# A change to a kernel

A Trainium2 kernel in raw Bass. Each change is traced through the code before it is run; then its result is given, and at the end why.

## The inputs

From the reference program:

~~~python
kernel_name = 'mk_rec_standalone_d1_rec_r8_b08e5a'
~~~

The reference program's inputs, by name, type and shape:

~~~text
r_dense_inputs: float32 [2048, 13]
r_sparse_inputs: int32 [2048, 26]
L0_rec_tables: float32 [26, 12500, 32]
L0_rec_w_z: float32 [26, 32, 256]
L0_rec_w_p: float32 [26, 26, 256]
L0_rec_l_b: float32 [256]
L0_rec_W1: float32 [269, 128]
L0_rec_b1: float32 [128]
L0_rec_Wf: float32 [128, 1]
L0_rec_bf: float32 [1]
~~~

## The kernel

This version passes the check below.

~~~python
from contextlib import ExitStack
import concourse.bass as bass
from concourse import mybir
F32 = mybir.dt.float32
I32 = mybir.dt.int32
U32 = mybir.dt.uint32
ALU = mybir.AluOpType
ACT = mybir.ActivationFunctionType
AX = mybir.AxisListType
P = 128
Q = 32
BANK = 512
DMA = 16
GROUPS = 4
FINE = [(0, 4), (4, 6), (6, 8), (8, 10), (10, 12)] + [(f, f + 1) for f in range(12, 26)]
UNITS = [[(0, 4), (4, 8), (8, 12), (12, 14), (14, 16)] + [(f, f + 1) for f in range(16, 26)]] * (GROUPS - 1) + [FINE]
STAGES = [[(0, 4), (4, 8), (8, 10), (10, 12), (12, 13), (13, 14)] + [(f, f + 1) for f in range(14, 26)]] * (GROUPS - 1) + [FINE]
PAIRS = 351
def pnn_kernel(nc, dense, sparse, tables, w_z, w_low, w_high, l_b, W1, b1, Wf, bf, out):
    BATCH, NF = sparse.shape
    ND = dense.shape[1]
    _, VOCAB, E = tables.shape
    NP, H = w_low.shape
    H1 = W1.shape[1]
    TILES = BATCH // P
    PER = P // E
    CH = (NF + PER - 1) // PER
    LAST = NF - PER * (CH - 1)
    HALVES = H // P
    QUADS = P // Q
    K = BANK // P
    ROUNDS = TILES // K
    FIRST_TILES = K
    FIRST_FIELDS = 2
    NU = len(UNITS[0])
    NS = len(STAGES[0])
    ALL_STAGES = sum(len(stages) for stages in STAGES)
    MOVED = CH - 1
    BLOCKS = 3
    PLACES = 3
    BLOCK = PLACES * Q
    LATE = LAST * E
    EARLY = NP - (P - LATE)
    TAIL = BLOCKS
    MOVES = [(0, 4), (4, MOVED), (MOVED, CH)]
    NM = len(MOVES)
    SP_MOVE = 1
    PAIR_MOVES = [(0, 2), (2, 3), (TAIL, TAIL + 1)]
    NPM = len(PAIR_MOVES)
    COPIES = 4
    LAST_NS = len(STAGES[ROUNDS - 1])
    POOL_STAGE = LAST_NS - 2
    HALF = K // 2
    PART = BANK // 2
    PRODS = 4
    def pairs_before(g):
        return g * (g + 1) // 2
    def stage_pairs(r, s):
        first, end = STAGES[r][s]
        return pairs_before(end) - pairs_before(first)
    def chunk_fields(j):
        return LAST if j == CH - 1 else PER
    def chunk_rows(j):
        return E * chunk_fields(j)
    def unit_of(r, f):
        return next(u for u, (first, end) in enumerate(UNITS[r]) if first <= f < end)
    def move_of(j):
        return next(m for m, (first, end) in enumerate(MOVES) if first <= j < end)
    def pair_move_of(c):
        return next(m for m, (first, end) in enumerate(PAIR_MOVES) if first <= c < end)
    def block_rows(c):
        return min(EARLY - BLOCK * c, BLOCK) if c < TAIL else P
    def stage_of(r, f):
        return next(s for s, (first, end) in enumerate(STAGES[r]) if first <= f < end)
    NPAIRS = pairs_before(NF)
    MOST = max(stage_pairs(r, s) for r in range(ROUNDS) for s in range(len(STAGES[r])))
    assert E == Q and PER == QUADS and BATCH % (P * K) == 0 and ND <= Q and H1 == P
    assert NPAIRS == NP == PAIRS and BLOCK * (BLOCKS - 1) < EARLY <= BLOCK * BLOCKS and LATE == 2 * Q
    assert ROUNDS == GROUPS and all(UNITS[r][-1][1] == STAGES[r][-1][1] == NF for r in range(ROUNDS))
    table_rows = tables.rearrange("f v e -> (f v) e")
    with ExitStack() as ctx:
        def sb(name, shape, dt=F32):
            return ctx.enter_context(nc.sbuf_tensor(name, shape, dt))
        def ps(name, shape):
            return ctx.enter_context(nc.psum_tensor(name, shape, F32))
        def sem(name):
            return ctx.enter_context(nc.semaphore(name))
        raw = sb("raw", [P, TILES, NF], I32)
        wrap = sb("wrap", [P, TILES, NF])
        bounded = sb("bounded", [P, TILES, NF])
        field_start = sb("field_start", [P, NF], I32)
        which = sb("which", [P, TILES, NF], U32)
        ident = sb("ident", [P, P])
        dense_in = sb("dense_in", [P, TILES, Q])
        dense_T = sb("dense_T", [ND, ROUNDS, QUADS, K, Q])
        wz = sb("wz", [P, MOVED, H])
        w_pair = sb("w_pair", [P, TAIL + 1, H])
        w_back = sb("w_back", [P, TAIL + 1, H])
        w1 = sb("w1", [P, HALVES, H1])
        w1_dense = sb("w1_dense", [ND, H1])
        wf = sb("wf", [H1, 1])
        lb_col = sb("lb_col", [P, HALVES])
        b1_col = sb("b1_col", [H1, 1])
        bf_one = sb("bf_one", [1, 1])
        rows = sb("rows", [P, 2, NF, K, E])
        rows_T = sb("rows_T", [P, CH, PER, K, Q])
        field_rows = sb("field_rows", [P, MOVED, QUADS, K, Q])
        prod = sb("prod", [P, PRODS, K * MOST * E])
        pairs = sb("pairs", [P, K, NP])
        pairs_T = sb("pairs_T", [P, TAIL + 1, K, PLACES, Q])
        pair_rows = sb("pair_rows", [P, TAIL + 1, QUADS, K, Q])
        hidden0 = sb("hidden0", [P, HALVES, BANK])
        hidden1 = sb("hidden1", [H1, BANK])
        scores = sb("scores", [1, BATCH])
        ps_copy = ps("ps_copy", [P, COPIES, PER, K, E])
        ps_h0 = ps("ps_h0", [P, HALVES, BANK])
        ps_h1 = ps("ps_h1", [P, BANK])
        ps_end = ps("ps_end", [P, BANK])
        raw_in = sem("raw_in")
        rest_in = sem("rest_in")
        dense_loaded = sem("dense_loaded")
        wz_in = sem("wz_in")
        w_pair_in = sem("w_pair_in")
        mlp_in = sem("mlp_in")
        start_made = sem("start_made")
        ident_zero = sem("ident_zero")
        ident_made = sem("ident_made")
        wrap_made = sem("wrap_made")
        bounded_made = sem("bounded_made")
        which_made = sem("which_made")
        dense_zeroed = sem("dense_zeroed")
        w_pair_made = sem("w_pair_made")
        dense_turned = sem("dense_turned")
        dense_made = sem("dense_made")
        landed = [[sem(f"landed_{r}_{u}") for u in range(len(UNITS[r]))] for r in range(ROUNDS)]
        copied = sem("copied")
        multiplied = sem("multiplied")
        summed = sem("summed")
        pool_multiplied = sem("pool_multiplied")
        pool_added = sem("pool_added")
        pool_summed = sem("pool_summed")
        rows_moved = sem("rows_moved")
        last_rows_moved = sem("last_rows_moved")
        rows_turned = sem("rows_turned")
        rows_laid = sem("rows_laid")
        pairs_turned = sem("pairs_turned")
        pairs_laid = sem("pairs_laid")
        tail_turned = sem("tail_turned")
        lz_summed = sem("lz_summed")
        lp_summed = sem("lp_summed")
        hidden0_made = sem("hidden0_made")
        half_summed = sem("half_summed")
        half_made = sem("half_made")
        part_made = sem("part_made")
        h1_summed = sem("h1_summed")
        hidden1_made = sem("hidden1_made")
        logit_made = sem("logit_made")
        scored = sem("scored")
        stored = sem("stored")
        MLP_LOADS = 6
        PAIR_END = [BLOCK * PAIR_MOVES[0][1], BLOCK * PAIR_MOVES[1][1], NP]
        FIELD_END = [next(g for g in range(NF) if pairs_before(g + 1) >= end) for end in PAIR_END]
        def ps_copy_bank(c):
            return ps_copy[:, c, :, :, :].rearrange("p f k e -> p (f k e)")
        def products(r, s):
            return prod[:, (NS * r + s) % PRODS, 0:K * stage_pairs(r, s) * E].rearrange("p (k n e) -> p k n e", k=K, e=E)
        block = ctx.enter_context(nc.Block())
        @block.sync
        def _(sp):
            indices = sparse.rearrange("(p t) f -> p t f", t=TILES)
            sp.dma_start(raw[:, 0:FIRST_TILES, :], indices[:, 0:FIRST_TILES, :]).then_inc(raw_in, DMA)
            sp.dma_start(raw[:, FIRST_TILES:, :], indices[:, FIRST_TILES:, :]).then_inc(rest_in, DMA)
            sp.wait_ge(dense_zeroed, 1)
            sp.dma_start(dense_in[:, :, 0:ND], dense.rearrange("(p t) d -> p t d", t=TILES)).then_inc(dense_loaded, DMA)
            wz_rows = w_z.rearrange("f e h -> (f e) h")
            sp.dma_start(wz[:, :, :], wz_rows[0:MOVED * P, :].rearrange("(j p) h -> p j h", p=P)).then_inc(wz_in, DMA)
            sp.dma_start(w_pair[0:LATE, TAIL, :], wz_rows[MOVED * P:, :]).then_inc(wz_in, DMA)
            for w, w_dram in ((w_pair, w_low), (w_back, w_high)):
                sp.dma_start(w[0:BLOCK, 0:BLOCKS, :], w_dram[0:BLOCK * BLOCKS, :].rearrange("(c p) h -> p c h", p=BLOCK))\
                    .then_inc(w_pair_in, DMA)
                sp.dma_start(w[LATE:P, TAIL, :], w_dram[EARLY:NP, :]).then_inc(w_pair_in, DMA)
            sp.dma_start(w1[:, :, :], W1[0:H, :].rearrange("(c p) n -> p c n", p=P)).then_inc(mlp_in, DMA)
            sp.dma_start(w1_dense[:, :], W1[H:H + ND, :]).then_inc(mlp_in, DMA)
            sp.dma_start(wf[:, :], Wf[:, :]).then_inc(mlp_in, DMA)
            with nc.allow_non_contiguous_dma(reason="bias columns, a few hundred values"):
                sp.dma_start(lb_col[:, :], l_b.rearrange("(c p) -> p c", p=P)).then_inc(mlp_in, DMA)
                sp.dma_start(b1_col[:, :], b1.rearrange("(p o) -> p o", o=1)).then_inc(mlp_in, DMA)
            sp.dma_start(bf_one[:, :], bf.rearrange("(p o) -> p o", o=1)).then_inc(mlp_in, DMA)
            r = ROUNDS - 1
            first, end = MOVES[SP_MOVE]
            sp.wait_ge(rows_turned, CH * r + end)
            sp.wait_ge(lz_summed, MOVED * (r - 1) + end)
            for q in range(QUADS):
                for u in range(PER):
                    sp.dma_start(field_rows[Q * u:Q * (u + 1), first:end, q, :, :].rearrange("p c k b -> p c (k b)"),
                                 rows_T[Q * q:Q * (q + 1), first:end, u, :, :].rearrange("p c k b -> p c (k b)"))\
                        .then_inc(rows_moved, DMA)
            sp.wait_ge(rows_turned, CH * (r + 1))
            sp.wait_ge(lp_summed, (TAIL + 1) * r)
            for q in range(QUADS // 2):
                for u in range(LAST):
                    sp.dma_start(pair_rows[Q * u:Q * (u + 1), TAIL, q, :, :].rearrange("p k b -> p (k b)"),
                                 rows_T[Q * q:Q * (q + 1), MOVED, u, :, :].rearrange("p k b -> p (k b)"))\
                        .then_inc(last_rows_moved, DMA)
            sp.wait_ge(scored, ROUNDS + 1)
            sp.dma_start(out.rearrange("b o -> o b"), scores[:, :]).then_inc(stored, DMA)
            sp.wait_ge(stored, DMA)
        @block.gpsimd
        def _(pool):
            nc.gpsimd.iota(field_start[:, :], pattern=[[VOCAB, NF]], base=0, channel_multiplier=0)\
                .then_inc(start_made, 1)
            nc.gpsimd.memset(ident[:, :], 0.0).then_inc(ident_zero, 1)
            pool.wait_ge(ident_zero, 1)
            nc.gpsimd.affine_select(out=ident[:, :], in_=ident[:, :], compare_op=ALU.not_equal, fill=1.0, base=0,
                                    pattern=[[-1, P]], channel_multiplier=1).then_inc(ident_made, 1)
            for r in range(ROUNDS):
                if r == 1:
                    pool.wait_ge(which_made, 3)
                if r >= 2:
                    pool.wait_ge(multiplied, NS * (r - 1))
                    pool.wait_ge(rows_turned, CH * (r - 1))
                for f in range(NF):
                    if r == 0 and f == 0:
                        pool.wait_ge(which_made, 1)
                    if r == 0 and f == FIRST_FIELDS:
                        pool.wait_ge(which_made, 2)
                    for k in range(K):
                        t = K * r + k
                        nc.gpsimd.indirect_dma_start(
                            rows[:, r % 2, f, k, :], None, table_rows,
                            bass.IndirectOffsetOnAxis(ap=which[:, t, f:f + 1], axis=0),
                        ).then_inc(landed[r][unit_of(r, f)], DMA)
            r = ROUNDS - 1
            for s in range(POOL_STAGE, LAST_NS):
                low = 0 if s == POOL_STAGE else HALF
                n = NS * r + s
                first, end = STAGES[r][s]
                pool.wait_ge(landed[r][unit_of(r, end - 1)], DMA * K)
                pool.wait_ge(summed, n - PRODS + 1)
                for g in range(first, end):
                    at = pairs_before(g) - pairs_before(first)
                    own = rows[:, r % 2, g, low:K, :].rearrange("p k (o e) -> p k o e", o=1)
                    ins = nc.gpsimd.tensor_tensor(products(r, s)[:, low:K, at:at + g + 1, :],
                                                  own.broadcast_to([P, K - low, g + 1, E]),
                                                  rows[:, r % 2, 0:g + 1, low:K, :].rearrange("p f k e -> p k f e"), ALU.mult)
                ins.then_inc(pool_multiplied, 1)
            part = products(r, LAST_NS - 1)[:, HALF:K, :, :]
            for added, wide in enumerate((E // 2, E // 4, E // 8, E // 16)):
                if added:
                    pool.wait_ge(pool_added, added)
                else:
                    pool.wait_ge(pool_multiplied, LAST_NS - POOL_STAGE)
                nc.gpsimd.tensor_tensor(part[:, :, :, 0:wide], part[:, :, :, 0:wide], part[:, :, :, wide:2 * wide],
                                        ALU.add).then_inc(pool_added, 1)
            pool.wait_ge(pool_added, 4)
            nc.gpsimd.tensor_tensor(pairs[:, HALF:K, pairs_before(NF - 1):].rearrange("p k (n o) -> p k n o", o=1),
                                    part[:, :, :, 0:1], part[:, :, :, 1:2], ALU.add).then_inc(pool_summed, 1)
        @block.vector
        def _(dve):
            def indices(n, first, end, first_field, end_field):
                part = (slice(None), slice(first, end), slice(first_field, end_field))
                nc.vector.tensor_scalar(wrap[part], raw[part], 0.0, float(VOCAB), ALU.is_lt, ALU.mult)\
                    .then_inc(wrap_made, 1)
                dve.wait_ge(wrap_made, n)
                nc.vector.scalar_tensor_tensor(out=bounded[part], in0=raw[part], scalar=float(VOCAB - 1),
                                               in1=wrap[part], op0=ALU.min, op1=ALU.add).then_inc(bounded_made, 1)
                dve.wait_ge(bounded_made, n)
                starts = field_start[:, first_field:end_field].rearrange("p (o f) -> p o f", o=1)\
                    .broadcast_to([P, end - first, end_field - first_field])
                nc.vector.scalar_tensor_tensor(out=which[part], in0=bounded[part], scalar=0.0, in1=starts,
                                               op0=ALU.max, op1=ALU.add).then_inc(which_made, 1)
            def multiply(r, s):
                n = NS * r + s
                first, end = STAGES[r][s]
                skipped = 1 if r == ROUNDS - 1 and s > POOL_STAGE else 0
                dve.wait_ge(copied, NU * r + unit_of(r, end - 1) + 1 - skipped)
                if n >= PRODS:
                    dve.wait_ge(summed, n - PRODS + 1)
                tiles = HALF if skipped else K
                for g in range(first, end):
                    u = unit_of(r, g)
                    own = ps_copy[:, (NU * r + u) % COPIES, g - UNITS[r][u][0], 0:tiles, :].rearrange("p k (o e) -> p k o e", o=1)
                    at = pairs_before(g) - pairs_before(first)
                    ins = nc.vector.tensor_tensor(products(r, s)[:, 0:tiles, at:at + g + 1, :],
                                                  own.broadcast_to([P, tiles, g + 1, E]),
                                                  rows[:, r % 2, 0:g + 1, 0:tiles, :].rearrange("p f k e -> p k f e"), ALU.mult)
                ins.then_inc(multiplied, 1)
            def add_up(r, s):
                n = NS * r + s
                first, end = (pairs_before(g) for g in STAGES[r][s])
                tiles = K
                if r == ROUNDS - 1 and s == POOL_STAGE:
                    dve.wait_ge(pool_multiplied, 1)
                elif r == ROUNDS - 1 and s > POOL_STAGE:
                    dve.wait_ge(multiplied, n)
                    tiles = HALF
                else:
                    dve.wait_ge(multiplied, n + 1)
                if r and s == 0:
                    dve.wait_ge(pairs_turned, NPM * r)
                    dve.wait_ge(tail_turned, r)
                nc.vector.tensor_reduce(pairs[:, 0:tiles, first:end], products(r, s)[:, 0:tiles, :, :], AX.X, ALU.add)\
                    .then_inc(summed, 1)
            def turn_rows(r, j):
                n = chunk_fields(j)
                for u in range(unit_of(r, PER * j), unit_of(r, PER * j + n - 1) + 1):
                    first, end = UNITS[r][u]
                    dve.wait_ge(landed[r][u], DMA * K * (end - first))
                if r:
                    dve.wait_ge(rows_laid, NM * (r - 1) + move_of(j) + 1)
                nc.vector.transpose(rows_T[:, j, 0:n, :, :].rearrange("p f k b -> p (f k b)"),
                                    rows[:, r % 2, PER * j:PER * j + n, :, :].rearrange("p f k e -> p (f k e)"))\
                    .then_inc(rows_turned, 1)
            def turn_pairs(r, m):
                first, end = PAIR_MOVES[m]
                dve.wait_ge(summed, NS * r + stage_of(r, FIELD_END[m]) + 1)
                if r == ROUNDS - 1 and m == NPM - 1:
                    dve.wait_ge(pool_summed, 1)
                if r:
                    dve.wait_ge(pairs_laid, NPM * (r - 1) + m + 1)
                if first < TAIL:
                    nc.vector.transpose(pairs_T[:, first:end, :, :, :].rearrange("p c k u b -> p k c (u b)"),
                                        pairs[:, :, BLOCK * first:BLOCK * end].rearrange("p k (c x) -> p k c x", x=BLOCK))\
                        .then_inc(pairs_turned, 1)
                else:
                    nc.vector.transpose(pairs_T[:, TAIL, :, 0:LAST, :].rearrange("p k u b -> p k (u b)"),
                                        pairs[:, :, EARLY:NP]).then_inc(pairs_turned, 1)
            def lay_tail(r):
                if r:
                    dve.wait_ge(lp_summed, (TAIL + 1) * r)
                for u in range(LAST):
                    for q in range(QUADS // 2):
                        ins = nc.vector.transpose(pair_rows[LATE + Q * u:LATE + Q * (u + 1), TAIL, q, :, :],
                                                  pairs[Q * q:Q * (q + 1), :, EARLY + Q * u:EARLY + Q * (u + 1)])
                ins.then_inc(tail_turned, 1)
            def make_hidden0_half(r):
                dve.wait_ge(half_summed, HALVES)
                nc.vector.tensor_scalar(hidden0[:, 1, :], ps_h0[:, 1, :], lb_col[:, 1:2], 0.0, ALU.add, ALU.max)\
                    .then_inc(half_made, 1)
            def make_hidden1_part():
                dve.wait_ge(h1_summed, ROUNDS + 1)
                dve.wait_ge(logit_made, ROUNDS - 1)
                nc.vector.tensor_scalar(hidden1[:, PART:], ps_end[:, 0:PART], b1_col[:, 0:1], 0.0, ALU.add, ALU.max)\
                    .then_inc(part_made, 1)
            dve.wait_ge(raw_in, DMA)
            dve.wait_ge(start_made, 1)
            indices(1, 0, FIRST_TILES, 0, FIRST_FIELDS)
            indices(2, 0, FIRST_TILES, FIRST_FIELDS, NF)
            nc.vector.memset(dense_in[:, :, :], 0.0).then_inc(dense_zeroed, 1)
            dve.wait_ge(rest_in, DMA)
            indices(3, FIRST_TILES, TILES, 0, NF)
            dve.wait_ge(dense_turned, 1)
            for u in range(K):
                ins = nc.vector.tensor_scalar(dense_T[:, :, :, u, :],
                                              ps_end[Q * u:Q * u + ND, :].rearrange("d (r q b) -> d r q b", q=QUADS, b=Q),
                                              0.0, None, ALU.max)
            ins.then_inc(dense_made, 1)
            dve.wait_ge(w_pair_in, 4 * DMA)
            nc.vector.tensor_tensor(w_pair[0:BLOCK, 0:BLOCKS, :], w_pair[0:BLOCK, 0:BLOCKS, :],
                                    w_back[0:BLOCK, 0:BLOCKS, :], ALU.add)
            nc.vector.tensor_tensor(w_pair[LATE:P, TAIL, :], w_pair[LATE:P, TAIL, :], w_back[LATE:P, TAIL, :], ALU.add)\
                .then_inc(w_pair_made, 1)
            for r in range(ROUNDS):
                for s in range(len(STAGES[r]) + 1):
                    if s < len(STAGES[r]):
                        for j in range(CH):
                            if s == stage_of(r, UNITS[r][unit_of(r, PER * j + chunk_fields(j) - 1)][0]):
                                turn_rows(r, j)
                        if r < ROUNDS - 1 or s != POOL_STAGE:
                            multiply(r, s)
                    if s:
                        add_up(r, s - 1)
                        for m in range(NPM):
                            if stage_of(r, FIELD_END[m]) == s - 1:
                                turn_pairs(r, m)
                lay_tail(r)
            make_hidden0_half(ROUNDS - 1)
            make_hidden1_part()
        @block.scalar
        def _(act):
            def copy_fields(r, u):
                first, end = UNITS[r][u]
                n = NU * r + u - COPIES
                if n >= 0:
                    before = r if u >= COPIES else r - 1
                    last = UNITS[before][n - NU * before][1] - 1
                    act.wait_ge(multiplied, NS * before + stage_of(before, last) + 1)
                act.wait_ge(landed[r][u], DMA * K * (end - first))
                nc.scalar.copy(ps_copy[:, (NU * r + u) % COPIES, 0:end - first, :, :],
                               rows[:, r % 2, first:end, :, :]).then_inc(copied, 1)
            def lay_rows(r, m, q):
                first, end = MOVES[m]
                if q == 0:
                    act.wait_ge(rows_turned, CH * r + end)
                    if r:
                        act.wait_ge(lz_summed, MOVED * (r - 1) + end)
                for u in range(PER):
                    ins = nc.scalar.copy(field_rows[Q * u:Q * (u + 1), first:end, q, :, :],
                                         rows_T[Q * q:Q * (q + 1), first:end, u, :, :])
                if q == QUADS - 1:
                    ins.then_inc(rows_laid, 1)
            def lay_last_rows(r):
                act.wait_ge(rows_turned, CH * (r + 1))
                if r:
                    act.wait_ge(lp_summed, (TAIL + 1) * r)
                for q in range(QUADS // 2 if r == ROUNDS - 1 else 0, QUADS):
                    for u in range(LAST):
                        ins = nc.scalar.copy(pair_rows[Q * u:Q * (u + 1), TAIL, q, :, :],
                                             rows_T[Q * q:Q * (q + 1), MOVED, u, :, :])
                ins.then_inc(rows_laid, 1)
            def lay_pairs(r, m, u):
                first, end = PAIR_MOVES[m]
                if u == 0:
                    act.wait_ge(pairs_turned, NPM * r + m + 1)
                    if r:
                        act.wait_ge(lp_summed, (TAIL + 1) * (r - 1) + end)
                for q in range(QUADS):
                    ins = nc.scalar.copy(pair_rows[Q * u:Q * (u + 1), first:end, q, :, :],
                                         pairs_T[Q * q:Q * (q + 1), first:end, :, u, :])
                if u == PLACES - 1:
                    ins.then_inc(pairs_laid, 1)
            def lay_last_pairs(r):
                act.wait_ge(pairs_turned, NPM * (r + 1))
                for u in range(LAST):
                    for q in range(QUADS // 2, QUADS):
                        ins = nc.scalar.copy(pair_rows[LATE + Q * u:LATE + Q * (u + 1), TAIL, q, :, :],
                                             pairs_T[Q * q:Q * (q + 1), TAIL, :, u, :])
                ins.then_inc(pairs_laid, 1)
            def make_hidden0(r):
                if r == 0:
                    act.wait_ge(mlp_in, DMA * MLP_LOADS)
                else:
                    act.wait_ge(h1_summed, r)
                if r < ROUNDS - 1:
                    act.wait_ge(lp_summed, (TAIL + 1) * (r + 1))
                else:
                    act.wait_ge(half_summed, 1)
                for h in range(HALVES if r < ROUNDS - 1 else 1):
                    nc.scalar.activation(hidden0[:, h, :], ps_h0[:, h, :], ACT.Relu, bias=lb_col[:, h:h + 1])\
                        .then_inc(hidden0_made, 1)
            def make_hidden1(r):
                act.wait_ge(h1_summed, r + 1)
                if r:
                    act.wait_ge(logit_made, r)
                columns = slice(0, PART if r == ROUNDS - 1 else BANK)
                nc.scalar.activation(hidden1[:, columns], ps_h1[:, columns], ACT.Relu, bias=b1_col[:, 0:1])\
                    .then_inc(hidden1_made, 1)
            def make_scores(r):
                act.wait_ge(logit_made, r + 1)
                places = scores[:, :].rearrange("o (q b t) -> o q t b", q=QUADS, t=TILES)[:, :, K * r:K * (r + 1), :]
                nc.scalar.activation(places, ps_end[0:1, :].rearrange("o (q t b) -> o q t b", q=QUADS, b=Q), ACT.Sigmoid,
                                     bias=bf_one[:, 0:1]).then_inc(scored, 1)
            def make_scores_part(p):
                act.wait_ge(logit_made, ROUNDS + p)
                half = QUADS // 2
                places = scores[:, :].rearrange("o (q b t) -> o q t b", q=QUADS, t=TILES)\
                    [:, half * p:half * (p + 1), K * (ROUNDS - 1):, :]
                nc.scalar.activation(places, ps_copy_bank(p)[0:1, 0:PART].rearrange("o (q t b) -> o q t b", q=half, b=Q), ACT.Sigmoid,
                                     bias=bf_one[:, 0:1]).then_inc(scored, 1)
            for r in range(ROUNDS - 1):
                for u, (first, end) in enumerate(UNITS[r]):
                    copy_fields(r, u)
                    if r and first == 0:
                        lay_last_pairs(r - 1)
                        make_hidden0(r - 1)
                    if r and first == 4:
                        make_hidden1(r - 1)
                    if r and first == 8:
                        make_scores(r - 1)
                    if first in (14, 16, 17, 18):
                        lay_rows(r, 0, (14, 16, 17, 18).index(first))
                    if 20 <= first < 23:
                        lay_pairs(r, 0, first - 20)
                    if first == 23:
                        lay_rows(r, SP_MOVE, 0)
                    if first == 24:
                        lay_rows(r, SP_MOVE, 1)
                for q in range(2, QUADS):
                    lay_rows(r, SP_MOVE, q)
                for u in range(PLACES):
                    lay_pairs(r, 1, u)
                lay_last_rows(r)
            r = ROUNDS - 1
            for u, (first, end) in enumerate(UNITS[r]):
                if u != POOL_STAGE:
                    copy_fields(r, u)
                if first == 0:
                    lay_last_pairs(r - 1)
                    make_hidden0(r - 1)
                if first == 4:
                    make_hidden1(r - 1)
                if first == 8:
                    make_scores(r - 1)
                if 15 <= first < 19:
                    lay_rows(r, 0, first - 15)
                if 22 <= first < 24:
                    lay_pairs(r, 0, first - 22)
                if first == 24:
                    lay_pairs(r, 0, PLACES - 1)
            for u in range(PLACES):
                lay_pairs(r, 1, u)
            lay_last_rows(r)
            lay_last_pairs(ROUNDS - 1)
            make_hidden0(ROUNDS - 1)
            make_hidden1(ROUNDS - 1)
            for p in range(HALVES):
                make_scores_part(p)
        @block.tensor
        def _(pe):
            pe.wait_ge(ident_made, 1)
            pe.wait_ge(dense_loaded, DMA)
            for g in range(TILES // QUADS):
                ins = nc.tensor.transpose(ps_end[:, g * P:(g + 1) * P],
                                          dense_in[:, QUADS * g:QUADS * (g + 1), :].rearrange("p t d -> p (t d)"),
                                          ident[:, :])
            ins.then_inc(dense_turned, 1)
            pe.wait_ge(dense_made, 1)
            def sum_lz(r, j):
                if r == 0 and j == 0:
                    pe.wait_ge(wz_in, DMA * 2)
                if r and j == 0:
                    pe.wait_ge(hidden0_made, HALVES * r)
                if r == ROUNDS - 1 and move_of(j) == SP_MOVE:
                    pe.wait_ge(rows_moved, DMA * QUADS * PER)
                else:
                    pe.wait_ge(rows_laid, NM * r + move_of(j) + 1)
                for h in range(HALVES):
                    ins = nc.tensor.matmul(ps_h0[:, h, :], wz[:, j, h * P:(h + 1) * P],
                                           field_rows[:, j, :, :, :].rearrange("p q t b -> p (q t b)"),
                                           start=(j == 0), stop=False)
                ins.then_inc(lz_summed, 1)
            def sum_lp(r, c):
                if r == 0 and c == 0:
                    pe.wait_ge(w_pair_made, 1)
                pe.wait_ge(pairs_laid, NPM * r + pair_move_of(c) + 1)
                if c == TAIL:
                    pe.wait_ge(rows_laid, NM * (r + 1) - (1 if r == ROUNDS - 1 else 0))
                    if r == ROUNDS - 1:
                        pe.wait_ge(last_rows_moved, DMA * QUADS // 2 * LAST)
                    pe.wait_ge(tail_turned, r + 1)
                n = block_rows(c)
                for h in range(HALVES):
                    ins = nc.tensor.matmul(ps_h0[:, h, :], w_pair[0:n, c, h * P:(h + 1) * P],
                                           pair_rows[0:n, c, :, :, :].rearrange("p q t b -> p (q t b)"),
                                           start=False, stop=(c == TAIL))
                    if r == ROUNDS - 1 and c == TAIL:
                        ins.then_inc(half_summed, 1)
                if r < ROUNDS - 1 or c < TAIL:
                    ins.then_inc(lp_summed, 1)
            def sum_dense(r):
                if r == 0:
                    pe.wait_ge(mlp_in, DMA * MLP_LOADS)
                else:
                    pe.wait_ge(hidden1_made, r)
                columns = dense_T[:, r, :, :, :].rearrange("d q t b -> d (q t b)")
                if r < ROUNDS - 1:
                    nc.tensor.matmul(ps_h1[:, :], w1_dense[:, :], columns, start=True, stop=False)
                else:
                    pe.wait_ge(scored, r)
                    nc.tensor.matmul(ps_h1[:, 0:PART], w1_dense[:, :], columns[:, 0:PART], start=True, stop=False)
                    nc.tensor.matmul(ps_end[:, 0:PART], w1_dense[:, :], columns[:, PART:], start=True, stop=False)
            def sum_h1(r):
                for h in range(HALVES):
                    pe.wait_ge(hidden0_made, HALVES * r + h + 1)
                    ins = nc.tensor.matmul(ps_h1[:, :], w1[:, h, :], hidden0[:, h, :], start=False, stop=(h == HALVES - 1))
                ins.then_inc(h1_summed, 1)
            def sum_h1_parts():
                for h in range(HALVES):
                    if h:
                        pe.wait_ge(half_made, 1)
                    else:
                        pe.wait_ge(hidden0_made, HALVES * (ROUNDS - 1) + 1)
                    for p in range(HALVES):
                        bank = ps_end if p else ps_h1
                        ins = nc.tensor.matmul(bank[:, 0:PART], w1[:, h, :], hidden0[:, h, PART * p:PART * (p + 1)],
                                               start=False, stop=(h == HALVES - 1))
                        if h == HALVES - 1:
                            ins.then_inc(h1_summed, 1)
            def sum_logit_part(p):
                if p:
                    pe.wait_ge(part_made, 1)
                else:
                    pe.wait_ge(hidden1_made, ROUNDS)
                    pe.wait_ge(multiplied, ALL_STAGES - 1)
                nc.tensor.matmul(ps_copy_bank(p)[0:1, 0:PART], wf[:, :], hidden1[:, PART * p:PART * (p + 1)], start=True, stop=True)\
                    .then_inc(logit_made, 1)
            def sum_logit(r):
                pe.wait_ge(hidden1_made, r + 1)
                if r:
                    pe.wait_ge(scored, r)
                nc.tensor.matmul(ps_end[0:1, :], wf[:, :], hidden1[:, :], start=True, stop=True).then_inc(logit_made, 1)
            for r in range(ROUNDS):
                for j in range(*MOVES[0]):
                    sum_lz(r, j)
                for c in range(*PAIR_MOVES[0]):
                    sum_lp(r, c)
                sum_dense(r)
                for j in range(*MOVES[1]):
                    sum_lz(r, j)
                for c in range(*PAIR_MOVES[1]):
                    sum_lp(r, c)
                sum_lp(r, TAIL)
                if r < ROUNDS - 1:
                    sum_h1(r)
                    sum_logit(r)
            sum_h1_parts()
            for p in range(HALVES):
                sum_logit_part(p)
_INS = ['r_dense_inputs', 'r_sparse_inputs', 'L0_rec_tables', 'L0_rec_w_z', 'w_low', 'w_high', 'L0_rec_l_b',
        'L0_rec_W1', 'L0_rec_b1', 'L0_rec_Wf', 'L0_rec_bf']
def kernel(**inputs):
    import numpy as _np
    import concourse.bacc as _bacc
    from concourse import mybir as _mybir
    from concourse.bass_utils import run_bass_kernel_spmd as _run
    w_p = _np.asarray(inputs['L0_rec_w_p'])
    places = [(f, g) for g in range(w_p.shape[0]) for f in range(g + 1)]
    w_low = _np.zeros((PAIRS, w_p.shape[2]), w_p.dtype)
    w_high = _np.zeros_like(w_low)
    for i, (f, g) in enumerate(places):
        w_low[i] = w_p[f, g]
        if f < g:
            w_high[i] = w_p[g, f]
    laid = dict(inputs, w_low=w_low, w_high=w_high)
    nc = _bacc.Bacc("TRN2", target_bir_lowering=False, num_devices=1, dynamic_dma_scratch_size=8192)
    arrays, args = {}, []
    for name in _INS:
        a = _np.ascontiguousarray(laid[name])
        arrays[f"in_{name}"] = a
        args.append(nc.dram_tensor(f"in_{name}", a.shape, _mybir.dt.from_np(a.dtype), kind="ExternalInput").ap())
    batch = inputs['r_dense_inputs'].shape[0]
    args.append(nc.dram_tensor("out_0", (batch, 1), _mybir.dt.float32, kind="ExternalOutput").ap())
    pnn_kernel(nc, *args)
    r = _run(nc, [arrays], core_ids=[0])
    return r.results[0]["out_0"]
~~~

## The check

Each version is built for the chip and then run in the instruction-level simulator with its race detector on. The run must end, and the outputs must be finite and agree with the reference within bounds. A version can fail by a data race, a semaphore race, a deadlock, NaN or inf, wrong values, a read of memory that it has not written, or a refusal by the build. The simulator fills memory that was never written with NaN and refuses most reads of bytes that still belong to an earlier tile.

## Change 1, to the kernel above

~~~diff
--- before.py
+++ after.py
@@ -13,8 +13,8 @@
 DMA = 16
 GROUPS = 4
 FINE = [(0, 4), (4, 6), (6, 8), (8, 10), (10, 12)] + [(f, f + 1) for f in range(12, 26)]
-UNITS = [[(0, 4), (4, 8), (8, 12), (12, 14), (14, 16)] + [(f, f + 1) for f in range(16, 26)]] * (GROUPS - 1) + [FINE]
-STAGES = [[(0, 4), (4, 8), (8, 10), (10, 12), (12, 13), (13, 14)] + [(f, f + 1) for f in range(14, 26)]] * (GROUPS - 1) + [FINE]
+UNITS = [[(0, 4), (4, 8), (8, 12)] + [(f, f + 2) for f in range(12, 26, 2)]] * (GROUPS - 1) + [FINE]
+STAGES = [[(0, 4), (4, 8), (8, 10)] + [(f, f + 2) for f in range(10, 24, 2)] + [(24, 25), (25, 26)]] * (GROUPS - 1) + [FINE]
 PAIRS = 351
 def pnn_kernel(nc, dense, sparse, tables, w_z, w_low, w_high, l_b, W1, b1, Wf, bf, out):
     BATCH, NF = sparse.shape
@@ -45,8 +45,8 @@
     MOVES = [(0, 4), (4, MOVED), (MOVED, CH)]
     NM = len(MOVES)
     SP_MOVE = 1
-    PAIR_MOVES = [(0, 2), (2, 3), (TAIL, TAIL + 1)]
-    NPM = len(PAIR_MOVES)
+    PAIR_MOVES = [[(0, 3), (TAIL, TAIL + 1)]] * (GROUPS - 1) + [[(0, 2), (2, 3), (TAIL, TAIL + 1)]]
+    NPM = len(PAIR_MOVES[0])
     COPIES = 4
     LAST_NS = len(STAGES[ROUNDS - 1])
     POOL_STAGE = LAST_NS - 2
@@ -66,8 +66,8 @@
         return next(u for u, (first, end) in enumerate(UNITS[r]) if first <= f < end)
     def move_of(j):
         return next(m for m, (first, end) in enumerate(MOVES) if first <= j < end)
-    def pair_move_of(c):
-        return next(m for m, (first, end) in enumerate(PAIR_MOVES) if first <= c < end)
+    def pair_move_of(r, c):
+        return next(m for m, (first, end) in enumerate(PAIR_MOVES[r]) if first <= c < end)
     def block_rows(c):
         return min(EARLY - BLOCK * c, BLOCK) if c < TAIL else P
     def stage_of(r, f):
@@ -158,8 +158,10 @@
         scored = sem("scored")
         stored = sem("stored")
         MLP_LOADS = 6
-        PAIR_END = [BLOCK * PAIR_MOVES[0][1], BLOCK * PAIR_MOVES[1][1], NP]
-        FIELD_END = [next(g for g in range(NF) if pairs_before(g + 1) >= end) for end in PAIR_END]
+        def last_field(r, m):
+            first, end = PAIR_MOVES[r][m]
+            pairs_end = NP if first == TAIL else min(BLOCK * end, EARLY)
+            return next(g for g in range(NF) if pairs_before(g + 1) >= pairs_end)
         def ps_copy_bank(c):
             return ps_copy[:, c, :, :, :].rearrange("p f k e -> p (f k e)")
         def products(r, s):
@@ -274,8 +276,8 @@
                 first, end = STAGES[r][s]
                 skipped = 1 if r == ROUNDS - 1 and s > POOL_STAGE else 0
                 dve.wait_ge(copied, NU * r + unit_of(r, end - 1) + 1 - skipped)
-                if n >= PRODS:
-                    dve.wait_ge(summed, n - PRODS + 1)
+                if n >= PRODS - 1 and n % 2:
+                    dve.wait_ge(summed, n + 1 - PRODS + 1)
                 tiles = HALF if skipped else K
                 for g in range(first, end):
                     u = unit_of(r, g)
@@ -303,21 +305,20 @@
                     .then_inc(summed, 1)
             def turn_rows(r, j):
                 n = chunk_fields(j)
-                for u in range(unit_of(r, PER * j), unit_of(r, PER * j + n - 1) + 1):
-                    first, end = UNITS[r][u]
-                    dve.wait_ge(landed[r][u], DMA * K * (end - first))
+                if r == ROUNDS - 1 and j == CH - 1:
+                    dve.wait_ge(landed[r][POOL_STAGE], DMA * K)
                 if r:
                     dve.wait_ge(rows_laid, NM * (r - 1) + move_of(j) + 1)
                 nc.vector.transpose(rows_T[:, j, 0:n, :, :].rearrange("p f k b -> p (f k b)"),
                                     rows[:, r % 2, PER * j:PER * j + n, :, :].rearrange("p f k e -> p (f k e)"))\
                     .then_inc(rows_turned, 1)
             def turn_pairs(r, m):
-                first, end = PAIR_MOVES[m]
-                dve.wait_ge(summed, NS * r + stage_of(r, FIELD_END[m]) + 1)
-                if r == ROUNDS - 1 and m == NPM - 1:
+                first, end = PAIR_MOVES[r][m]
+                dve.wait_ge(summed, NS * r + stage_of(r, last_field(r, m)) + 1)
+                if r == ROUNDS - 1 and first == TAIL:
                     dve.wait_ge(pool_summed, 1)
                 if r:
-                    dve.wait_ge(pairs_laid, NPM * (r - 1) + m + 1)
+                    dve.wait_ge(pairs_laid, NPM * (r - 1) + pair_move_of(r - 1, first) + 1)
                 if first < TAIL:
                     nc.vector.transpose(pairs_T[:, first:end, :, :, :].rearrange("p c k u b -> p k c (u b)"),
                                         pairs[:, :, BLOCK * first:BLOCK * end].rearrange("p k (c x) -> p k c x", x=BLOCK))\
@@ -363,15 +364,15 @@
             for r in range(ROUNDS):
                 for s in range(len(STAGES[r]) + 1):
                     if s < len(STAGES[r]):
-                        for j in range(CH):
-                            if s == stage_of(r, UNITS[r][unit_of(r, PER * j + chunk_fields(j) - 1)][0]):
-                                turn_rows(r, j)
                         if r < ROUNDS - 1 or s != POOL_STAGE:
                             multiply(r, s)
+                        for j in range(CH):
+                            if s == stage_of(r, PER * j + chunk_fields(j) - 1):
+                                turn_rows(r, j)
                     if s:
                         add_up(r, s - 1)
-                        for m in range(NPM):
-                            if stage_of(r, FIELD_END[m]) == s - 1:
+                        for m in range(len(PAIR_MOVES[r])):
+                            if stage_of(r, last_field(r, m)) == s - 1:
                                 turn_pairs(r, m)
                 lay_tail(r)
             make_hidden0_half(ROUNDS - 1)
@@ -380,9 +381,9 @@
         def _(act):
             def copy_fields(r, u):
                 first, end = UNITS[r][u]
-                n = NU * r + u - COPIES
-                if n >= 0:
-                    before = r if u >= COPIES else r - 1
+                n = NU * r + u + 1 - COPIES
+                if n >= 0 and n % 2 == 0:
+                    before = r if u + 1 >= COPIES else r - 1
                     last = UNITS[before][n - NU * before][1] - 1
                     act.wait_ge(multiplied, NS * before + stage_of(before, last) + 1)
                 act.wait_ge(landed[r][u], DMA * K * (end - first))
@@ -409,7 +410,7 @@
                                              rows_T[Q * q:Q * (q + 1), MOVED, u, :, :])
                 ins.then_inc(rows_laid, 1)
             def lay_pairs(r, m, u):
-                first, end = PAIR_MOVES[m]
+                first, end = PAIR_MOVES[r][m]
                 if u == 0:
                     act.wait_ge(pairs_turned, NPM * r + m + 1)
                     if r:
@@ -420,7 +421,7 @@
                 if u == PLACES - 1:
                     ins.then_inc(pairs_laid, 1)
             def lay_last_pairs(r):
-                act.wait_ge(pairs_turned, NPM * (r + 1))
+                act.wait_ge(pairs_turned, NPM * r + len(PAIR_MOVES[r]))
                 for u in range(LAST):
                     for q in range(QUADS // 2, QUADS):
                         ins = nc.scalar.copy(pair_rows[LATE + Q * u:LATE + Q * (u + 1), TAIL, q, :, :],
@@ -462,23 +463,19 @@
                     copy_fields(r, u)
                     if r and first == 0:
                         lay_last_pairs(r - 1)
+                    if r and first == 12:
                         make_hidden0(r - 1)
-                    if r and first == 4:
+                    if r and first == 14:
                         make_hidden1(r - 1)
-                    if r and first == 8:
+                    if r and first == 16:
                         make_scores(r - 1)
-                    if first in (14, 16, 17, 18):
-                        lay_rows(r, 0, (14, 16, 17, 18).index(first))
-                    if 20 <= first < 23:
-                        lay_pairs(r, 0, first - 20)
-                    if first == 23:
-                        lay_rows(r, SP_MOVE, 0)
-                    if first == 24:
-                        lay_rows(r, SP_MOVE, 1)
-                for q in range(2, QUADS):
+                    if first in (16, 18):
+                        for q in range(first - 16, first - 14):
+                            lay_rows(r, 0, q)
+                for q in range(QUADS):
                     lay_rows(r, SP_MOVE, q)
                 for u in range(PLACES):
-                    lay_pairs(r, 1, u)
+                    lay_pairs(r, 0, u)
                 lay_last_rows(r)
             r = ROUNDS - 1
             for u, (first, end) in enumerate(UNITS[r]):
@@ -486,10 +483,11 @@
                     copy_fields(r, u)
                 if first == 0:
                     lay_last_pairs(r - 1)
+                if first == 12:
                     make_hidden0(r - 1)
-                if first == 4:
+                if first == 13:
                     make_hidden1(r - 1)
-                if first == 8:
+                if first == 14:
                     make_scores(r - 1)
                 if 15 <= first < 19:
                     lay_rows(r, 0, first - 15)
@@ -532,7 +530,7 @@
             def sum_lp(r, c):
                 if r == 0 and c == 0:
                     pe.wait_ge(w_pair_made, 1)
-                pe.wait_ge(pairs_laid, NPM * r + pair_move_of(c) + 1)
+                pe.wait_ge(pairs_laid, NPM * r + pair_move_of(r, c) + 1)
                 if c == TAIL:
                     pe.wait_ge(rows_laid, NM * (r + 1) - (1 if r == ROUNDS - 1 else 0))
                     if r == ROUNDS - 1:
@@ -592,12 +590,13 @@
             for r in range(ROUNDS):
                 for j in range(*MOVES[0]):
                     sum_lz(r, j)
-                for c in range(*PAIR_MOVES[0]):
-                    sum_lp(r, c)
+                if r == ROUNDS - 1:
+                    for c in range(*PAIR_MOVES[r][0]):
+                        sum_lp(r, c)
                 sum_dense(r)
                 for j in range(*MOVES[1]):
                     sum_lz(r, j)
-                for c in range(*PAIR_MOVES[1]):
+                for c in range(0 if r < ROUNDS - 1 else PAIR_MOVES[r][0][1], TAIL):
                     sum_lp(r, c)
                 sum_lp(r, TAIL)
                 if r < ROUNDS - 1:
~~~

### Trace

1. Hunks in order.
- `UNITS`: rounds 0-2 get 10 units, `FINE` keeps 19. `STAGES`: rounds 0-2 get 12 stages. `NU` becomes 10 and `NS` 12; `MOST`, `prod`, the `landed` count, and the slots of `ps_copy` and `prod` change.
- `PAIR_MOVES` is per round, `NPM` = 2; `pair_move_of(r, c)` and `last_field(r, m)` are new.
- `multiply`: waits on `summed` only for odd n.
- `turn_rows`: `landed` waits dropped except unit 17 in round 3. `turn_pairs`: new indices.
- DVE loop: `turn_rows` now follows `multiply`.
- `copy_fields`: waits on `multiplied` only for even `N + 1 - COPIES`, with N = NU*r+u.
- ACT loop: hidden and score steps move later; pair and row moves are regrouped. PE: `sum_lp` order and waits.

2. Space. `MOST` = 23+24 = 47 from stage (22,24). Taking TILES = 16 and H = 256, bytes per partition are: `raw`, `wrap`, `bounded`, `which` 6656; `field_start` 104; `ident` 512; `dense_in` 2048; `dense_T` 8192; `wz` 6144; `w_pair` and `w_back` 8192; `w1` 1024; `w1_dense` 512; four tiny columns 20; `rows` 26624; `rows_T` 14336; `field_rows` 12288; `prod` 4*4*47*32*4 = 96256; `pairs` 5616; `pairs_T` 6144; `pair_rows` 8192; `hidden0` 4096; `hidden1` 2048; `scores` 8192. The sum is 217196. The Trainium skill's SBUF page gives 224 KiB active, 229376; less the 8192 scratch set in the code that is 221184. About 3.9 KB remain, if the scratch counts per partition. A small refusal risk stays.

3. Pair moves. Rounds 0-2: `pairs_turned` and `pairs_laid` rise by 2 each. `turn_pairs(3, 1)` has first = 2, and `pair_move_of(2, 2)` = 0 gives `pairs_laid` >= 5, the increment of `lay_pairs(2, 0, 2)`. `turn_pairs(3, 2)` needs 6. `lay_last_pairs(3)` needs 6+3 = 9. The wide transpose reads columns 0:288; column 287 belongs to field 23, and `last_field` = 23 waits for stage 9 of the round. In rounds 1 and 2 `lay_pairs(r, 0, 0)` waits `lp_summed` >= 4(r-1)+3. The counts agree.

4. `multiply` parity. Odd n waits `summed` >= n-2, which also serves n+1 (needs n+1-3). Can the skipped stage break this? n = 36+17 = 53 is odd and skipped; n = 54 is even and has no wait, yet needs 51. Before it, at s = 17, `turn_pairs(3, 1)` runs: `stage_of` of field 23 is 16, so it waits `summed` >= 36+16+1 = 53. That line covers slot 2.

5. `turn_rows` without `landed`. Round 0, j = 2: field 11 is in stage 3, and `multiply(0, 3)` has waited `copied` >= 3, each copy following its own `landed` wait. Round 2, j = 6: stage 11, `copied` >= 30. Round 3, j = 6: unit 17 is not copied, but `dve.wait_ge(landed[r][POOL_STAGE], DMA * K)` covers it.

6. `multiply(3, 18)` now precedes that wait, yet reads `rows[:, r % 2, 0:g + 1, 0:tiles, :]` with g = 25, field 24 included. It waits `copied` >= 30+18+1-1 = 48, whose last copy followed `landed[3][18]`, not `landed[3][17]`. Does the later gather's count vouch for the earlier? The Trainium skill's DMA page says a SWDGE transfer gets a strongly ordered increment from all 16 engines, landing after every earlier write of that engine, which supports it on one queue. The same page also warns against relying on one queue for order, so this remains a lesser doubt.

7. Deadlock. Round 1: `lay_last_pairs(0)` at unit 0 needs `pairs_turned` >= 2, reached at the end of DVE round 0, which needs `copied` = 10, already issued. `make_hidden0(0)` at field 12 needs `lp_summed` >= 4; PE reaches it from `pairs_laid` 2, `rows_laid` 3 and `tail_turned` 1. `make_hidden1(0)` at 14 and scores at 16 follow. `lay_rows(1, 0, 0)` at unit 5 needs `rows_turned` 11, made by stage 5 from copied unit 4. In round 3 fields 12, 13 and 14 start units in `FINE`. N = 5 waits for unit 2's last stage, 3: `multiplied` >= 4, needing from ACT only `copied` 3. No cycle appears.

8. Rows reuse: Pool in round 2 waits `multiplied` >= 12 and `rows_turned` >= 7, all of round 0; the copies come before those multiplies. Closed.

9. `copy_fields` parity. Copy N overwrites the bank of unit N-4. Odd N has n = N-3 even and waits for unit N-3's multiply; even N relies on the wait of N-1. First trips: N = 3 waits unit 0, N = 4 is served by it. Middle: N = 11 waits unit 8 of round 0, `multiplied` >= 10, and serves N = 12. Last: does the skipped unit matter here? `if u != POOL_STAGE: copy_fields(r, u)` omits u = 17, N = 47, n = 44, exactly an even one. Next is u = 18, N = 48, n = 45, odd, so no `multiplied` wait.

10. N = 48 writes bank 48 % 4 = 0. Its previous content is N = 44, u = 14, field 21, read by DVE in `multiply(3, 14)`. ACT's last `multiplied` wait is at N = 45: n = 42, unit 12, `multiplied` >= 49, stage 12 only. Stage 14 needs 51.

11. Could another ACT wait cover it? Between N = 45 and N = 48, `lay_pairs(3, 0, 0)` waits `pairs_turned` >= 7. `turn_pairs(3, 0)` has last field 19, stage 12, so it runs at s = 13, after `multiply(3, 13)` and before `multiply(3, 14)`. `lp_summed` >= 10 concerns round 2. The `lay_pairs` calls with u = 1, 2 have no waits. `landed[3][18]` comes from gathers whose Pool gate was `multiplied` >= 24. `lay_rows(3, 0, 0)` needed `rows_turned` 25, stage 8. Nothing orders DVE's read of bank 0 by stage 14 before ACT's write. Timing may usually separate them, but no semaphore does.

12. Ranking: the unordered ACT write of `ps_copy` bank 0 against the DVE read in `multiply(3, 14)` is the firm finding, a WAR on a PSUM bank across two engines. The tight space and the field 24 read are weaker. The forecast is that the race detector reports a data race.

Verdict before the run: it fails with a data race (chance of passing: 7 in 100).

### Result

The version failed with a data race.

~~~text
PsumBankConflict: PSUM bank conflict (core 0): Activation WRITE(ps_copy) and the earlier DVE READ(ps_copy) both use PSUM bank 0, partitions 0-31, and nothing orders them: the earlier instruction is DVE instruction #210 and engine Activation is only synchronized with DVE instructions through #209.
Prior Instruction I-1759 : DVE TensorTensor wait:S[copied]>=45 out=[dt.float32@prod_set+12032:[[24064, 128], [1, 2816]]] in=[dt.float32@ps_copy_set:[[2048, 128], [32, 4], [0, 22], [1, 32]], dt.float32@rows_set+3328:[[6656, 128], [32, 4], [128, 22], [1, 32]]] op=AluOpType.mult  update:S[multiplied]++1
Current Instruction I-2169 : ACT TensorCopy wait:S[landed_3_18]>=64 out=[dt.float32@ps_copy_set:[[2048, 128], [1, 128]]] in=[dt.float32@rows_set+6528:[[6656, 128], [1, 128]]]  update:S[copied]++1
~~~

## Trying a fix

Steps 9 to 11 found this: I-2169, waiting on `landed_3_18`, is copy N = 48 into bank 0, and I-1759, DVE #210, is `multiply(3, 14)`. The skipped copy 47 carried its wait. The same skipped unit leaves step 6's field 24 read without `landed[3][17]`; both are mended.

~~~diff
--- before.py
+++ after.py
@@ -277,4 +277,6 @@
                 skipped = 1 if r == ROUNDS - 1 and s > POOL_STAGE else 0
                 dve.wait_ge(copied, NU * r + unit_of(r, end - 1) + 1 - skipped)
+                if skipped:
+                    dve.wait_ge(landed[r][POOL_STAGE], DMA * K)
                 if n >= PRODS - 1 and n % 2:
                     dve.wait_ge(summed, n + 1 - PRODS + 1)
@@ -383,5 +385,5 @@
                 first, end = UNITS[r][u]
                 n = NU * r + u + 1 - COPIES
-                if n >= 0 and n % 2 == 0:
+                if n >= 0 and (n % 2 == 0 or (r == ROUNDS - 1 and u == POOL_STAGE + 1)):
                     before = r if u + 1 >= COPIES else r - 1
                     last = UNITS[before][n - NU * before][1] - 1
~~~

Copy 48 now computes n = 45, unit 15, and waits `multiplied` >= 52, past the 51 that bank 0 needs. `multiply(3, 15)` needs from ACT only `copied` >= 46, already issued, so no cycle arises. The added `landed[3][17]` wait depends only on Pool's gathers and precedes the read of field 24. Space is unchanged. What remains is a fault hidden behind this one, perhaps in the dropped `landed` waits or the regrouped pair moves; their counts agree, so this weighs lightly. Chance of passing: 88 in 100.

The patched version passed the check.

The pass bears out that the `ps_copy` conflict is cured, though the patched version was not run on a chip. Copy 48 waits for 52 where 51 is enough, so it gives up its overlap with `multiply(3, 15)`; a wait for exactly unit N-4 there would keep it. The added `landed[3][17]` wait was not tested alone, so its need is unproven, and it makes the same wait in `turn_rows` redundant.

## Why change 1 failed

The rule is that accesses by two engines to the same PSUM bank and quadrant must be ordered by semaphores, directly or through a chain of other waits. It comes from the conflict check, and the Trainium skill's PSUM page agrees: a ScalarE write and a VectorE read in one bank and quadrant at once raise an error, with wrong data. Before the change every copy from N = 4 on waited for the multiply of its own unit N-4, so skipping one took no other copy's wait.

The trace in hindsight. Steps 9 and 10 decided it, and step 11 rightly found no other wait reaching `multiplied` 51. The runs settle step 2's space doubt: the build accepted the version, though TILES and H were assumed in the sum. Step 6's read of field 24 now follows a `landed[3][17]` wait in the patched version. The runs do not show whether it was needed, and the Trainium skill's DMA page, with strongly ordered increments from all 16 engines, supports the read even without it.

To carry over. When waits are thinned to every second iteration, list the iterations that another condition skips and check that none of them owns a wait its neighbour relies on.
